# A change to a kernel

A Trainium2 kernel in raw Bass. Each change is traced through the code before it is run; then its result is given, and at the end why.

## The inputs

From the reference program:

~~~python
kernel_name = 'mk_early_fusion_d2_tok_img256_r4_729ce2'
~~~

The reference program's inputs, by name, type and shape:

~~~text
x: float32 [32, 64, 64, 3]
txt: float32 [32, 128, 64]
L0_tok_fc0_w: float32 [3, 32]
L0_tok_fc0_b: float32 [32]
L0_tok_sw0: float32 [32, 32, 20, 20]
L0_tok_cw0: float32 [32, 32]
L0_tok_cb0: float32 [32]
L0_tok_sw1: float32 [32, 32, 20, 20]
L0_tok_cw1: float32 [32, 32]
L0_tok_cb1: float32 [32]
L0_tok_sw2: float32 [32, 32, 20, 20]
L0_tok_cw2: float32 [32, 32]
L0_tok_cb2: float32 [32]
L0_tok_sw3: float32 [32, 32, 20, 20]
L0_tok_cw3: float32 [32, 32]
L0_tok_cb3: float32 [32]
L0_tok_fc1_w: float32 [32, 64]
L0_tok_fc1_b: float32 [64]
L0_tok_fc2_w: float32 [64, 1]
L0_tok_fc2_b: float32 [1]
L0_attn_W_ih: float32 [64, 64]
L0_attn_W_hh: float32 [64, 64]
L0_attn_b_ih: float32 [64]
L0_attn_b_hh: float32 [64]
L0_ffn_gate_w: float32 [64, 8]
L0_ffn_gate_b: float32 [8]
L0_ffn_w1: float32 [8, 64, 256]
L0_ffn_b1: float32 [8, 256]
L0_ffn_w2: float32 [8, 256, 64]
L0_ffn_b2: float32 [8, 64]
L1_attn_Wq: float32 [512, 64]
L1_attn_Wk: float32 [64, 64]
L1_attn_Wv: float32 [64, 64]
L1_attn_Wo: float32 [64, 512]
L1_ffn_Wq_pk: float32 [64, 512]
L1_ffn_pk_keys: float32 [2, 64, 8, 32]
L1_ffn_Wq: float32 [64, 512]
L1_ffn_keys_table: float32 [32768, 64]
L1_ffn_values_table: float32 [32768, 64]
L1_ffn_Wo: float32 [512, 64]
~~~

## The kernel

This version passes the check below. Parts that the changes do not touch are left out, as marked.

~~~python
import numpy as np
import concourse.bass as bass
from concourse import mybir
from contextlib import ExitStack
F32 = mybir.dt.float32
I32 = mybir.dt.int32
U32 = mybir.dt.uint32
ALU = mybir.AluOpType
ACT = mybir.ActivationFunctionType
AX = mybir.AxisListType
B, SIDE, WID, MODES, LAYERS = 32, 64, 32, 20, 4
Q4 = 4
GB = 1
GROUPS = B // (Q4 * GB)
POS = SIDE * SIDE
ROWQ = POS // 512
CHUNKS = MODES // Q4
# ... lines 18 to 20 left out
F_T = ROWQ + CHUNKS
I_T = CHUNKS + ROWQ
T_LAYER = GB * (F_T + I_T)
# ... lines 24 to 26 left out
T_GROUP = LAYERS * T_LAYER + GB * ROWQ
CREDIT = 2
def fourier_constants():
# ... lines 30 to 32 left out
    f1 = np.zeros((2, SIDE, 2, MODES, 2))
    for a in range(2):
        f1[a, :, a, :, 0], f1[a, :, a, :, 1] = cos, -sin
    f2 = np.zeros((SIDE, 2, MODES, 2))
# ... lines 37 to 39 left out
    g3 = np.zeros((MODES, 2, SIDE, 2))
# ... lines 41 to 43 left out
    g4 = np.zeros((2, MODES, 2, 2, SIDE))
# ... lines 45 to 48 left out
SEQ, D = 192, 64
PAIRS = B // 2
TOK = 2 * SEQ
NT3 = TOK // 128
E, FF, CAP = 8, 256, 960
H, TOPK, NK = 8, 16, 64
# ... lines 55 to 60 left out
LOOKUPS = [(h, 4, 0, NC20) for h in (0, 4)] + [(h, 2, 8, NC50) for h in (0, 2, 4, 6)]
# ... lines 62 to 72 left out
def query_pairs():
    at = {}
# ... lines 75 to 82 left out
def number(plan, name, k):
    at = 0
    bank = next(b for n, b, _ in plan if n == name)
    for n, b, c in plan:
        if n == name:
            return bank, at + k
        if b == bank:
            at += c
def total(plan, bank):
    return sum(c for _, b, c in plan if b == bank)
# ... lines 93 to 99 stand in the diff
         "back": [3.5] * 3 + [2.6] * 4 + [2.2] * 3 + [7] * 7 + [4], "keep_x": [2], "rows": [1] * NT3 * H, "ahead": [1] * H, "hold": [1]}
STEPS.update({s + "1": STEPS[s + "0"] for s in ("forward", "mix", "inverse")})
BACK_IN = 3
U1 = 11
def when(section, mark):
    return float(np.interp(mark, range(len(STEPS[section]) + 1), np.cumsum([0] + STEPS[section])))
def weave(engine, chains, begun):
    ends = [sum(when(s, b) - when(s, a) for s, a, b in chain) for chain in chains]
    at = [0.0] * len(chains)
    left = [list(chain) for chain in chains]
    while any(left):
        first = None
# ... lines 112 to 127 left out
def whole(*sections):
    return [(s, 0, len(STEPS[s])) for s in sections]
LAYER_0, LAYER_1 = (tuple(s + str(n) for s in ("forward", "mix", "inverse")) for n in range(2))
def a_round(begin=(), layers=True, end=(), front=True, rows=True, back=True):
    tokenizer = [[*begin, *LAYER_0], ["forward1", "mix1", "inverse1", *end]] if layers else [[], []]
    turned = [("back", 0, BACK_IN)] if back else []
    return ([] if front else [[turned]]) + [
            [turned + whole("rnn", "moe", "att", "pk") if front else [], whole(*tokenizer[0]), whole("hold") + [("rows", 0, U1)] if rows else []],
            [whole("top") if front else [], [("back", BACK_IN, len(STEPS["back"]))] if back else [], whole(*tokenizer[1]),
# ... lines 137 to 143 stand in the diff
    beside = [[whole("rnn", "moe", "att", "pk"), whole(*LAYER_0), [("rows", H, 2 * H)]],
              [whole("top"), whole(*LAYER_1, "tokens"), [("rows", 2 * H, NT3 * H)]],
              [whole("keep_x")]]
    return alone, beside
HALF = POS // 2
def early_fusion(nc, xT, fc0, sw, cwb, fc1, fc2, f1, f2, g3, g4, txt, wrnn, brnn, gw, w1, w2, b2, wq, wk, wv, wot, wpk, keysT, wq5, wo5,
                 table, ident_in, tri_in, iota_in, eight_in, hbase_in, later_in, out):
    tok = nc.dram_tensor("tokens", (B, POS), F32, kind="Internal").ap()
    ctx = ExitStack()
    with ctx:
        sb = lambda n, s, d=F32: ctx.enter_context(nc.sbuf_tensor(n, s, d))
        sem = lambda n: ctx.enter_context(nc.semaphore(n))
        TP = [ctx.enter_context(nc.psum_tensor(f"TP{i}", [128, 512], F32)) for i in range(2)]
        MM = [ctx.enter_context(nc.psum_tensor(f"MM{i}", [128, 512], F32)) for i in range(2)]
        PB = [ctx.enter_context(nc.psum_tensor(f"PB{i}", [128, 512], F32)) for i in range(4)]
        IMG = sb("IMG", [128, GB, POS])
        U = sb("U", [128, SIDE * 2 * MODES])
        COORDS = U[0:Q4 * 3, 0:HALF]
        ROW = U[0:Q4, 0:HALF]
        TURN = sb("TURN", [128, 2, 512])
        FHID = TURN
        SPEC = sb("SPEC", [128, Q4, KWQ])
        SW = sb("SW", [128, 2, HM, SIDE_BY_SIDE * WID])
        CONV = sb("CONV", [128, 129])
        F1, F2, G3, G4 = (sb(n, s) for n, s in (("F1", [128, 80]), ("F2", [128, 40]), ("G3", [40, 128]), ("G4", [80, 128])))
        FW0 = sb("FW0", [Q4 * 3, 128]); FB0 = sb("FB0", [128, 1])
        FW1 = sb("FW1", [128, 2, 128]); FB1 = sb("FB1", [128, 1])
        FW2 = sb("FW2", [128, 2, 4]); FB2 = sb("FB2", [4, 1])
# ... lines 172 to 175 left out
        ID = sb("IDB", [128, 128]); TRI = sb("TRI", [128, 128]); ONES = sb("ONES", [128, 128])
# ... lines 177 to 179 left out
        SEARCH = sb("SEARCH", [128, 1600])
# ... lines 181 to 188 left out
        C50, CI, CR = (SEARCH[:, 400 * n:400 * n + 400].rearrange("p (h c) -> p h c", h=H) for n in range(3))
        FV = sb("FV", [128, H, TOPK]); FP = sb("FP", [128, H, TOPK], U32); PF = sb("PF", [128, H, TOPK]); EQ = SEARCH[:, 800:1600]
        FS = sb("FS", [128, H, TOPK]); S8 = sb("S8", [128, 2, H])
        IDX = sb("IDX", [128, NT3, H, TOPK], I32); WT = sb("WT", [128, NT3, H, TOPK]); XK = sb("XK", [128, NT3, D]); NT2 = sb("NT2", [128, TOK]); NTK = NT2[64:128, :]
        XC = sb("XC", [128, NT3, D]); NTC = NT2[0:64, :]
        GATH = sb("GATH", [128, RING, TOPK, 2 * D]); KV = sb("KV", [128, NT3, 2, H, D])
        Q5 = AREA2[:, :].rearrange("p (c n s q) -> p c n s q", c=H // 2, n=6, s=2); KVT = sb("KVT", [128, H, TOK]); VW = AREA3[:, :].rearrange("p (t h d) -> p t h d", t=NT3, h=H)
        P5 = AREA1[:, 3072:4608].rearrange("p (s h t) -> p s h t", s=2, h=4); NM5 = sb("NM5", [128, 2, 4]); DEN5 = sb("DEN5", [128, 2, 4]); PT = AREA4[:, :].rearrange("p (s n) -> p s n", s=3)
        OUTB = sb("OUTB", [128, NT3, D])
# ... lines 198 to 208 stand in the diff
        passed = {x: sem(f"{x}_passed") for x in ("PE", "DVE", "Pool")}
        block = ctx.enter_context(nc.Block())
        def fence(e):
            e.sem_inc(passed[str(e.engine).split(".")[-1]], 1)
        def event(name, it, k):
            return S[name], (it + 1) * PER[name] + k
# ... lines 215 to 217 left out
        def emptied(kind, it, name, k=0):
            b, n = number(PLANS[kind], name, k)
            return empt[kind, b], (it + 1) * total(PLANS[kind], b) + n + 1
# ... lines 221 to 225 left out
        def credits(e, names, banks=()):
            for n in names: e.sem_inc(S[n], PER[n])
            for k, b in banks:
                e.sem_inc(full[k, b], total(PLANS[k], b)); e.sem_inc(empt[k, b], total(PLANS[k], b))
# ... lines 230 to 243 stand in the diff
                e.dma_start(SW[32 * a:32 * a + 32, n % 2, :, WID * (a % SIDE_BY_SIDE):WID * (a % SIDE_BY_SIDE) + WID],
                            sw[bass.ds((l * CHUNKS + n // 2) * 128 + 32 * a, 32), HM * WID * (n % 2):HM * WID * (n % 2 + 1)].rearrange("i (m o) -> i m o", o=WID)).then_inc(sw_in[n % 2], 16)
        def sp_forward(e, g, l):
            yield 0
            e.wait_ge(mm_full, CREDIT + mm_layer(g, l))
            sp_half(e, l, 0)
            sp_half(e, l, 1)
            e.wait_ge(mm_out, CREDIT + mm_layer(g, l))
# ... lines 252 to 255 left out
        def sp_mix(e, g, l):
            for c in range(1, CHUNKS):
                yield c - 0.8
                e.wait_ge(sw_used, (g * LAYERS + l) * CHUNKS + c)
                sp_half(e, l, 2 * c)
                yield c - 0.4
                e.wait_ge(mm_full, CREDIT + mm_layer(g, l) + GB * F_T + c)
                sp_half(e, l, 2 * c + 1)
        def sp_tokens(e, g):
            for n in range(2 * GB):
# ... lines 266 to 271 stand in the diff
                if n % (ROWQ // 2) == 0:
                    e.wait_ge(coords_in, g * (2 * GB * 16) + 16 * (n // (ROWQ // 2)) + 16)
                c = n % (ROWQ // 2)
                p = mm_slot(e, mm_group(g), n)
                fence(e)
                e.matmul(p[:, :], FW0[:, :], COORDS[:, 512 * c:512 * c + 512], start=True, stop=True).then_inc(mm_full, 1)
        def mm_slot(e, base, n):
            e.wait_ge(mm_out, CREDIT + base + n - 1)
            return MM[n % 2]
        def tp_slot(e, base, n):
            e.wait_ge(tp_out, CREDIT + base + n - 1)
            return TP[n % 2]
        def t_forward(e, g, l, q):
            tb, mb = tp_layer(g, l) + q * F_T, mm_layer(g, l) + q * F_T
            def turn(c):
# ... lines 287 to 289 left out
                m.then_inc(tp_full, 1)
            def along_w(c):
                e.wait_ge(tp_out, CREDIT + tb + c + 1)
# ... lines 293 to 295 left out
                m.then_inc(mm_full, 1)
            yield 0
            if q == 0:
                e.wait_ge(mm_out, CREDIT + mb)
# ... lines 300 to 306 left out
            e.wait_ge(mm_out, CREDIT + mb + ROWQ)
            Uv = U[:, :].rearrange("p (k m) -> p k m", k=MODES)
            def turn2(i):
# ... lines 310 to 312 left out
                m.then_inc(tp_full, 1)
# ... lines 314 to 325 left out
        def t_mix(e, g, l):
            mb = mm_layer(g, l) + GB * F_T
# ... lines 328 to 344 left out
        def t_inverse(e, g, l, q):
            tb = tp_layer(g, l) + GB * F_T + q * I_T
            mb = mm_layer(g, l) + GB * F_T + CHUNKS + q * I_T
# ... lines 348 to 360 left out
            e.wait_ge(mm_out, CREDIT + mb)
# ... lines 362 to 368 left out
            e.wait_ge(mm_out, CREDIT + mb + CHUNKS)
            if q == 0:
                e.wait_ge(conv_in, (g * LAYERS + l) * 128 + 128)
            def turn4(c):
# ... lines 373 to 375 left out
                m.then_inc(tp_full, 1)
            def back_w(c):
                p = mm_slot(e, mb, CHUNKS + c)
                e.matmul(p[:, :], CONV[:, 0:128], IMG[:, q, 512 * c:512 * c + 512], start=True, stop=False, skip_group_check=True)
                e.wait_ge(tp_out, CREDIT + tb + CHUNKS + c + 1)
                for j in range(4):
                    m = e.matmul(p[:, 128 * j:128 * j + 128], TURN[0:80, (CHUNKS + c) % 2, 128 * j:128 * j + 128], G4[:, :], start=False, stop=True, skip_group_check=True)
                m.then_inc(mm_full, 1)
# ... lines 384 to 389 left out
        def t_tokens(e, g):
            mb, tb = mm_last(g), tp_last(g)
            yield 0
            e.wait_ge(mm_out, CREDIT + mb)
            for n in range(GB * ROWQ):
                yield n
                q, c = n // ROWQ, n % ROWQ
                for pr in range(2):
                    p = mm_slot(e, mb, 2 * n + pr)
                    e.matmul(p[:, :], FW1[:, pr, :], IMG[:, q, 512 * c:512 * c + 512], start=True, stop=True).then_inc(mm_full, 1)
                t = tp_slot(e, tb, n)
                yield n + 0.7
                for pr in range(2):
                    e.wait_ge(mm_out, CREDIT + mb + 2 * n + pr + 1)
# ... lines 404 to 409 stand in the diff
        def a_forward(e, g, l, q):
            mb = mm_layer(g, l) + q * F_T
            Uf = U[:, :].rearrange("p (k h r) -> p h k r", k=MODES, r=2)
            for c in range(ROWQ):
# ... lines 414 to 418 left out
        def a_mix(e, g, l):
            mb = mm_layer(g, l) + GB * F_T
# ... lines 421 to 424 left out
        def a_inverse(e, g, l, q):
            mb = mm_layer(g, l) + GB * F_T + CHUNKS + q * I_T
# ... lines 427 to 433 left out
        def a_coords(e, g):
            for n in range(GB * ROWQ):
                yield n + 0.5
                evac(e, mm_group(g), n, IMG[:, n // ROWQ, 512 * (n % ROWQ):512 * (n % ROWQ) + 512], (slice(None), slice(None)), ACT.Identity, bias=FB0[:, :])
        def a_tokens(e, g):
            for n in range(GB * ROWQ):
                yield n + 0.4
# ... lines 441 to 446 stand in the diff
        def swapped(e, base, n, slot, rows):
            e.wait_ge(tp_full, CREDIT + base + n + 1)
            e.tensor_copy(TURN[0:rows, slot, :].rearrange("p (x y c) -> p y x c", x=Q4, y=Q4),
                          TP[n % 2][0:rows, :].rearrange("p (y x c) -> p y x c", x=Q4, y=Q4)).then_inc(tp_out, 1)
        def v_forward(e, g, l, q):
            tb, mb = tp_layer(g, l) + q * F_T, mm_layer(g, l) + q * F_T
            for c in range(ROWQ):
                yield c - 0.3 if c else 0.1
                e.wait_ge(mm_full, CREDIT + mb + c - 1)
                copy(e, tb, c, TURN[:, c % 2, :], 128, 512)
            for i in range(CHUNKS):
                yield ROWQ + i - 0.3 if i else ROWQ + 0.1
                e.wait_ge(mm_full, CREDIT + mb + ROWQ + i - 1)
                swapped(e, tb, ROWQ + i, i % 2, 128)
        def v_inverse(e, g, l, q):
            tb = tp_layer(g, l) + GB * F_T + q * I_T
            mb = mm_layer(g, l) + GB * F_T + CHUNKS + q * I_T
            for i in range(CHUNKS):
                yield i - 0.3 if i else 0.1
                e.wait_ge(mm_full, CREDIT + mb + i - 1)
                swapped(e, tb, i, i % 2, 40)
            for c in range(ROWQ):
                yield CHUNKS + c - 0.3 if c else CHUNKS + 0.1
                e.wait_ge(mm_full, CREDIT + mb + CHUNKS + c - 1)
                copy(e, tb, CHUNKS + c, TURN[0:80, (CHUNKS + c) % 2, :], 80, 512)
        def v_tokens(e, g):
            for n in range(GB * ROWQ):
# ... lines 474 to 499 stand in the diff
                e.dma_start(d, s, **k).then_inc(const_in, 16); n[0] += 1
            e.wait_ge(mask_rows, 2)
            load(WRNN[:, :], wrnn)
            for i in range(2): load(BRNN[64:128, i:i + 1], brnn[i, :].rearrange("(a b) -> a b", b=1))
# ... lines 504 to 513 left out
            for p in range(2):
                for h in range(H):
                    load(KB[32 * (h % 4):32 * (h % 4) + 32, 2 * p + h // 4, 64 * (h % 4):64 * (h % 4) + 64], keysT[(p * H + h) * 32:(p * H + h) * 32 + 32, :])
            assert n[0] == NLOADS, n[0]
        NLOADS = 1 + 2 + 15 + E + 24 + 8 + 16
# ... lines 519 to 525 stand in the diff
                e.dma_start(d, s).then_inc(S["x_in"], 16)
        def sp_back(e, i):
            yield 17.2
            e.wait_ge(*event("out_sb", i, 1))
            e.dma_start(out[bass.ds(i * TOK, TOK), :].rearrange("(t p) d -> p t d", p=128), OUTB[:, :, :]).then_inc(S["stored"], 16)
# ... lines 531 to 537 stand in the diff
                    e.indirect_dma_start(GATH[:, r, k, :], None, table, bass.IndirectOffsetOnAxis(IDX[:, u // H, u % H, k:k + 1], 0)).then_inc(gath[r], 16)
        def bc(ap, n):
            return ap.rearrange("p (t o) -> p t o", o=1).to_broadcast([ap.shape[0], ap.shape[1], n])
        def normalize(e):
            total, var, y, a, half, c = (ST[:, i, :] for i in range(6))
            yield 0
            e.drain()
            e.tensor_reduce(total, X[:, :, :], AX.X, ALU.add); e.drain()
            e.scalar_tensor_tensor(N[:, :, :], bc(total, D), -1.0 / D, X[:, :, :], ALU.mult, ALU.add); e.drain()
            yield 1
            e.tensor_tensor(TMP[:, :, :], N[:, :, :], N[:, :, :], ALU.mult); e.drain()
            e.tensor_reduce(var, TMP[:, :, :], AX.X, ALU.add); e.drain()
            e.tensor_scalar(var, var, 1.0 / D, EPS, ALU.mult, ALU.add); e.drain()
            yield 2
            e.tensor_scalar(a.bitcast(I32), var.bitcast(I32), 1, None, ALU.logical_shift_right)
            e.tensor_scalar(half, var, -0.5, None, ALU.mult); e.drain()
            e.tensor_scalar(y.bitcast(I32), a.bitcast(I32), -1.0, float(0x5F3759DF), ALU.mult, ALU.add); e.drain()
            for k in range(4):
                if k == 1: yield 3
                e.tensor_tensor(c, y, y, ALU.mult); e.drain()
                e.tensor_tensor(c, c, half, ALU.mult); e.drain()
                e.scalar_tensor_tensor(y, c, 1.5, y, ALU.add, ALU.mult); e.drain()
            e.tensor_tensor(N[:, :, :], N[:, :, :], bc(y, D), ALU.mult).then_inc(S["normed"], 1)
        def v_rnn(e, j):
            yield 0
            e.wait_ge(*event("x_in", j, 80))
            fence(e)
            yield from normalize(e)
            yield 7.6
            e.wait_ge(*filled("front", j, "rnn_back"))
            e.tensor_tensor(X[:, :, :], X[:, :, :], PB[2][:, 0:192].rearrange("p (t d) -> p t d", d=D), ALU.add).then_inc(empt["front", 2], 1)
        def v_moe(e, j):
# ... lines 570 to 575 left out
            e.tensor_tensor(LG[:, :, :], L, bc(m, E), ALU.subtract).then_inc(empt["front", 1], 1)
            e.wait_ge(*emptied("front", j, "gate"))
            fence(e)
            e.drain().then_inc(S["shifted"], 1)
# ... lines 580 to 591 left out
            e.tensor_copy(NTR[96:96 + E, :], PB[0][0:E, 0:TOK]).then_inc(empt["front", 0], 1)
            yield 6.5
            e.wait_ge(*filled("front", j, "place"))
            e.tensor_tensor(LG[:, :, :], PB[1][:, 0:24].rearrange("p (t e) -> p t e", e=E), OH[:, :, :], ALU.mult).then_inc(empt["front", 1], 1)
# ... lines 596 to 605 left out
            e.tensor_tensor(Y[:, :, :], PB[1][:, 0:192].rearrange("p (t d) -> p t d", d=D), bc(sc, D), ALU.mult).then_inc(empt["front", 1], 1); e.drain()
# ... lines 607 to 614 left out
        def v_att(e, j):
# ... lines 616 to 626 left out
            def finish(b):
                e.wait_ge(*emptied("front", j, "scoreB", 3 * b + 2)); e.wait_ge(*emptied("front", j, "scoreA", 3 * b + 2))
                e.reciprocal(DEN[:, 12 * b:12 * b + 12], DEN[:, 12 * b:12 * b + 12]); e.drain()
                e.tensor_tensor(WON[:, :, :].rearrange("p (a c) d -> p a c d", a=3),
                                WOT[:, :, :].rearrange("p (a c) d -> p a c d", a=3),
                                DEN[:, 12 * b:12 * b + 12].rearrange("p (a c o) -> p a c o", a=3, o=1).to_broadcast([128, 3, 4, D]),
                                ALU.mult).then_inc(S["rden"], 1)
# ... lines 634 to 636 left out
                e.tensor_copy(Z2[:, :], PB[0][0:64, SEQ:2 * SEQ]).then_inc(empt["front", 0], 1)
            for n in range(12):
# ... lines 639 to 641 left out
                e.tensor_reduce(NM[:, 2 * n:2 * n + 2], PB[bank("front", name)][:, 0:384].rearrange("p (a t) -> p a t", t=SEQ), AX.X, ALU.max, negate=True).then_inc(S["maxed"], 2)
# ... lines 643 to 650 left out
            e.wait_ge(*filled("front", j, "att"))
            e.tensor_tensor(X[:, :, :], X[:, :, :], PB[2][:, 0:192].rearrange("p (t d) -> p t d", d=D), ALU.add).then_inc(empt["front", 2], 1)
# ... lines 653 to 657 left out
                e.tensor_copy(QPK[:, 2 * n + 1, :], PB[3][:, 0:TOK]).then_inc(empt["front", 3], 1)
# ... lines 659 to 661 left out
                e.tensor_copy(SIM[:, t, 1, :], PB[3][:, :]).then_inc(empt["front", 3], 1)
        def v_top(e, j):
            def weights(t):
                e.wait_ge(*event("exp_top", j, t + 1))
                e.tensor_reduce(S8[:, 0, :], FS[:, :, :], AX.X, ALU.add); e.drain()
# ... lines 667 to 729 stand in the diff
        def a_consume(e, i, u):
            yield u
            r = u % RING
            e.wait_ge(gath[r], (i * (NT3 * H // RING) + u // RING + 1) * 16 * TOPK)
            e.wait_ge(*event("kept_wt", i, u // H + 1))
# ... lines 735 to 737 left out
            m.then_inc(S["multiplied"], 1)
        def v_consume(e, i, u):
            yield u + 0.6
            e.wait_ge(*event("multiplied", i, u + 1))
            e.tensor_reduce(KV[:, u // H, :, u % H, :], GATH[:, u % RING, :, :].rearrange("p k (c d) -> p c d k", c=2), AX.X, ALU.add).then_inc(S["gather_free"], 1)
        def v_keep_x(e, j, back, front):
# ... lines 744 to 749 left out
            if front:
                e.wait_ge(*emptied("front", j, "pkT"))
                e.tensor_copy(XK[:, :, :], X[:, :, :])
                e.tensor_copy(NTK[:, :], NT4[:, :])
                e.drain().then_inc(S["kept_x"], 1)
        def v_back(e, i):
            yield 0
            e.drain().then_inc(S["weighted"], 1)
# ... lines 758 to 792 left out
            e.tensor_tensor(OUTB[p, t, :], XC[p, t, :], PB[1][p, 64 * t:64 * t + 64], ALU.add).then_inc(empt["back", 1], 1)
# ... lines 794 to 798 left out
        def kvt_out(e, n):
            t, hh = n // 2, n % 2
            dst = KVT[:, 4 * hh:4 * hh + 4, 128 * t:128 * t + 128]
            src = PB[2 + n % 2][:, :].rearrange("p (h n) -> p h n", n=128)
            return e.tensor_copy(dst, src) if n % 2 else e.activation(dst, src, ACT.Copy)
        def a_rnn(e, j):
            yield 4.4
            e.wait_ge(*filled("front", j, "xT"))
            e.activation(RS[0:64, :, :].rearrange("p a b -> p (a b)"), PB[0][0:64, 0:TOK], ACT.Copy).then_inc(empt["front", 0], 1)
            for s in range(2):
                yield 5.5 + s
                e.wait_ge(*filled("front", j, "rnn", s))
                e.activation(RS[64:128, 1 - s, :], PB[1][64:128, 0:SEQ], ACT.Tanh, bias=BSUM[64:128, :]).then_inc(empt["front", 1], 1)
        def a_moe(e, j):
            yield 4.3
            e.wait_ge(*filled("front", j, "moeT"))
            e.activation(NTR[0:64, :], PB[0][0:64, 0:TOK], ACT.Copy).then_inc(empt["front", 0], 1)
            yield 5
            e.wait_ge(*event("shifted", j, 1))
            e.activation(LE[:, :, :], LG[:, :, :], ACT.Exp).then_inc(S["exped"], 1)
            for n in range(16):
                name = ("hidA", "hidB")[n % 2]
                if n % 2 == 0: yield 6.5 + n // 2
                e.wait_ge(*filled("front", j, name, n // 2))
                e.activation(HID[:, n % 4, :], PB[2 + n % 2][:, 0:TOK], ACT.Relu).then_inc(empt["front", 2 + n % 2], 1)
            yield 7.1 + E
            e.wait_ge(*filled("front", j, "expert"))
            e.activation(YT[:, :], PB[0][0:64, 0:TOK], ACT.Copy).then_inc(empt["front", 0], 1)
        def a_att(e, j):
            yield 4.4
            e.wait_ge(*filled("front", j, "attT"))
            e.activation(NTR[0:64, :], PB[0][0:64, 0:TOK], ACT.Copy).then_inc(empt["front", 0], 1)
            for n in range(5):
                yield 5.5 + n
                e.wait_ge(*filled("front", j, "qkvA", n))
                if n < 4:
                    for dst, src in q_slots(2 * n, PB[2]):
                        ins = e.activation(dst, src, ACT.Copy, scale=float(1 / np.sqrt(np.float32(8))))
                else:
                    ins = e.activation(KT[:, :].rearrange("p (b c o) -> p b c o", b=2, c=3), PB[2][0:64, 0:TOK].rearrange("p (b o c) -> p b c o", b=2, c=3), ACT.Copy)
                ins.then_inc(empt["front", 2], 1)
            for n in range(12):
                yield 10.6 + n // 2
                name = ("scoreA", "scoreB")[n % 2]
                e.wait_ge(*event("maxed", j, 2 * n + 2))
                for a in range(2):
                    ins = e.activation(P[:, 2 * n + a, :], PB[2 + n % 2][:, SEQ * a:SEQ * a + SEQ], ACT.Exp, bias=NM[:, 2 * n + a:2 * n + a + 1], accum_out=DEN[:, 2 * n + a:2 * n + a + 1])
                ins.then_inc(empt["front", 2 + n % 2], 1)
# ... lines 847 to 913 left out
        def q_slots(h, bank):
            src = bank[0:64, 0:TOK].rearrange("p (b s r) -> p b r s", b=2, r=3)
# ... lines 916 to 924 left out
        def t_rnn(e, j):
            yield 4
            if not (isinstance(j, int) and j < 2):
                e.wait_ge(*event("out_sb", j - 3, 1))
                e.wait_ge(*emptied("back", j - 2, "kvA", 2)); e.wait_ge(*emptied("back", j - 2, "kvB", 2))
            t_turn(e, j, "xT", 1)
            yield 4.7
            e.wait_ge(*emptied("front", j, "xT"))
            for s in range(2):
                yield 5 + s
                e.wait_ge(*free("front", j, "rnn", s))
                fence(e)
                e.matmul(PB[1][64:128, 0:SEQ], WRNN[:, :], RS[:, s, :], start=True, stop=True).then_inc(full["front", 1], 1)
            yield 7
            e.wait_ge(*emptied("front", j, "rnn", 1))
            e.wait_ge(*free("front", j, "rnn_back"))
            fence(e)
            i64 = ID[64:128, 64:128]
            e.transpose(PB[2][:, 0:64], RS[64:128, 1, 0:128], i64)
            e.transpose(PB[2][0:64, 64:128], RS[64:128, 1, 128:192], i64)
            e.matmul(PB[2][64:128, 64:128], RS[64:128, 0, 0:64], i64, start=True, stop=True)
            e.transpose(PB[2][:, 128:192], RS[64:128, 0, 64:192], i64).then_inc(full["front", 2], 1)
        def t_moe(e, j):
# ... lines 948 to 1000 left out
        def t_att(e, j):
# ... lines 1002 to 1079 left out
        def t_back(e, i):
# ... lines 1081 to 1117 left out
            def turnp(nb):
                e.wait_ge(*event("scaled5", i, nb + 1))
# ... lines 1120 to 1127 left out
            def outs(nb):
                e.wait_ge(*emptied("back", i, "pt0", nb))
                if nb == 0: e.wait_ge(*emptied("back", i, "vwA", 2))
# ... lines 1131 to 1138 left out
            e.wait_ge(*emptied("back", i, "q5A", 1)); e.wait_ge(*emptied("back", i, "q5B", 1))
            yield 10
            sims(0); sims(1)
            for nb in range(6):
                yield 11 + nb
                if nb < 5: sims(2 * nb + 2); sims(2 * nb + 3)
                yield 11.6 + nb
# ... lines 1146 to 1161 stand in the diff
            run(beside, 0, 1, 2)
            with e.Fori(1, GROUPS - 1) as g:
                run(a_round(begin=("coords",)), 2 * g - 1, g + 1, 0)
                run(a_round(end=("tokens",)), 2 * g, g + 1, 2)
            with e.Fori(2 * GROUPS - 3, PAIRS - 1) as i:
                run(a_round(layers=False), i, GROUPS, None)
            run(a_round(layers=False, front=False), PAIRS - 1, None, None)
            run([[whole("back")]], PAIRS, None, None)
        def units(consume, e, i, lo, hi):
            def steps():
                for u in range(lo, hi): yield from consume(e, i, u)
            return steps
        def first_unit(i):
# ... lines 1175 to 1202 stand in the diff
            def before(e):
                for t in (FW0, FW1, FW2, CONV, KB, ONES, RS, OHS, AREA4, SW, WO5):
                    e.memset(t[:], 1.0 if t is ONES else 0.0).then_inc(zeroed, 1)
            before(e)
# ... lines 1207 to 1209 left out
        def _(e):
            def before(e):
                credits(e, ["normed", "shifted", "one_hot", "maxed", "rden", "shift_top", "kept_idx", "kept_wt", "kept_x", "gather_free", "weighted", "maxed5", "scaled5", "out_sb"],
                        [(k, b) for k in PLANS for b in range(4)])
# ... lines 1214 to 1244 stand in the diff
        g["x"].transpose(0, 3, 1, 2).reshape(B * 3, POS),
        np.concatenate([g["L0_tok_fc0_w"], g["L0_tok_fc0_b"][None]], 0),
        np.stack([g[f"L0_tok_sw{n}"] for n in range(LAYERS)]).reshape(LAYERS, WID, WID, MODES, Q4, CHUNKS)
          .transpose(0, 5, 4, 1, 3, 2).reshape(LAYERS * CHUNKS * 128, MODES * WID),
        np.concatenate([np.concatenate([g[f"L0_tok_cw{n}"].T, g[f"L0_tok_cb{n}"][:, None]], 1) for n in range(LAYERS)], 0),
# ... lines 1250 to 1294 left out
~~~

## The check

Each version is built for the chip and then run in the instruction-level simulator with its race detector on. The run must end, and the outputs must be finite and agree with the reference within bounds. A version can fail by a data race, a semaphore race, a deadlock, NaN or inf, wrong values, a read of memory that it has not written, or a refusal by the build. The simulator fills memory that was never written with NaN and refuses most reads of bytes that still belong to an earlier tile.

## Change 1, to the kernel above

~~~diff
--- before.py
+++ after.py
@@ -93,7 +93,7 @@
 PLANS = {"front": FRONT, "back": BACK}
 TOP_STEPS = 11
 STEPS = {"coords": [2.2] * (GB * ROWQ), "forward0": [1.7] * F_T, "mix0": [5.3] * CHUNKS, "inverse0": [2.8] * CHUNKS + [2.2] * ROWQ,
-         "tokens": [3.5] * (GB * ROWQ),
+         "tokens": [3.5] * (GB * ROWQ), "tokens_a": [2] * ROWQ, "tokens_b": [2] * ROWQ,
          "rnn": [4, 3, 2.5, 2.5, 1.2, 1.2, 1.2, 1.2], "moe": [2, 2.5, 2.5, 2.5, 3, 3, 3] + [4.6] * E + [6],
          "att": [2, 2.5, 2.5, 2.5, 1.5] + [3] * 5 + [3.3] * 6 + [5, 5], "pk": [2, 2.5, 2.5, 2.5, 1.5, 2.5, 2.5, 2.7, 2.7, 2.7],
          "top": [3, 3, 3, 3, 4, 4, 4, 4, 4, 4, 2] * NT3,
@@ -137,7 +137,7 @@
              [("rows", U1, NT3 * H)] if rows else []],
             [whole("keep_x")]]
 def first_rounds():
-    alone = [[whole("rnn", "moe", "att", "pk")],
+    alone = [[whole("rnn", "moe", "att", "pk"), whole("tokens_b")],
              [[("top", 0, TOP_STEPS)], whole("coords") + [("forward0", 0, ROWQ)]],
              [[("top", TOP_STEPS, len(STEPS["top"]))], [("forward0", ROWQ, F_T)] + whole(*LAYER_0[1:], *LAYER_1), whole("hold", "ahead")],
              [whole("keep_x")]]
@@ -198,11 +198,11 @@
         full = {(k, b): sem(f"{k}_full{b}") for k in PLANS for b in range(4)}
         empt = {(k, b): sem(f"{k}_out{b}") for k in PLANS for b in range(4)}
         PER = {"x_in": 80, "normed": 4, "shifted": 1, "exped": 1, "one_hot": 1, "h_kept": 1, "maxed": 24, "masked": 12,
-               "rden": 2, "shift_top": NT3, "exp_top": NT3, "kept_idx": NT3, "kept_wt": NT3, "kept_x": 1,
+               "rden": 2, "shift_top": NT3, "exp_top": NT3, "kept_idx": 2 * NT3, "kept_wt": NT3, "kept_x": 1,
                "gather_free": NT3 * H, "weighted": 1, "maxed5": 12, "scaled5": 6, "out_sb": 1, "stored": 16, "multiplied": NT3 * H}
         S = {n: sem(n) for n in PER}
         gath = [sem(f"gathered{r}") for r in range(RING)]
-        tokenizer_in, const_in, zeroed = sem("tokenizer_weights_in"), sem("mixer_weights_in"), sem("buffers_zeroed"); mask_rows = sem("mask_rows_set")
+        first_in = sem("first_weights_in"); tokenizer_in, const_in, zeroed = sem("tokenizer_weights_in"), sem("mixer_weights_in"), sem("buffers_zeroed"); mask_rows = sem("mask_rows_set")
         sw_used = sem("sw_first_half_used"); coords_in = sem("coords_in"); sw_in = [sem("sw_in0"), sem("sw_in1")]; conv_in = sem("conv_in")
         tp_full = sem("turned"); tp_out = sem("turned_out"); mm_full = sem("multiplied_full"); mm_out = sem("multiplied_out")
         row_out = sem("tokens_stored")
@@ -230,14 +230,16 @@
         tokv = tok.rearrange("b (h w) -> (b h) w", w=D)
         def mm_group(g): return M_GROUP * g
         def mm_layer(g, l): return M_GROUP * g + M_IN + M_LAYER * l
-        def tp_layer(g, l): return T_GROUP * g + T_LAYER * l
+        def tp_group(g): return 0 if isinstance(g, int) and g == 0 else T_GROUP * g + ROWQ
+        def tp_layer(g, l): return tp_group(g) + T_LAYER * l
         def mm_last(g): return M_GROUP * g + M_IN + LAYERS * M_LAYER
-        def tp_last(g): return T_GROUP * g + LAYERS * T_LAYER
+        def tp_last(g): return tp_group(g) + LAYERS * T_LAYER
+        def rows_stored(g): return 16 if isinstance(g, int) and g == 0 else 16 * (2 * g + 2) + 16
         def sp_coords(e, g):
             for n in range(2 * GB):
                 yield ROWQ // 2 * n
                 if n: e.wait_ge(mm_full, CREDIT + mm_group(g) + ROWQ // 2 * n)
-                else: e.wait_ge(row_out, 16 * 2 * GB * g + 16)
+                else: e.wait_ge(row_out, rows_stored(g))
                 e.dma_start(COORDS, xT[bass.ds((g * GB + n // 2) * (Q4 * 3), Q4 * 3), HALF * (n % 2):HALF * (n % 2) + HALF]).then_inc(coords_in, 16)
         def sp_half(e, l, n):
             for a in range(Q4):
@@ -266,6 +268,11 @@
                 yield ROWQ // 2 * (n + 1) - 0.05
                 e.wait_ge(tp_out, CREDIT + tp_last(g) + ROWQ // 2 * (n + 1))
                 e.dma_start(tok[bass.ds((g * GB + n // 2) * Q4, Q4), HALF * (n % 2):HALF * (n % 2) + HALF], ROW).then_inc(row_out, 16)
+        def sp_half_tokens(e, pr):
+            for n in range(2):
+                yield ROWQ // 2 * (n + 1) - 0.05
+                e.wait_ge(tp_out, CREDIT + tp_last(0) + ROWQ * pr + ROWQ // 2 * (n + 1))
+                e.dma_start(tok[2 * pr:2 * pr + 2, HALF * n:HALF * n + HALF], ROW[0:2, :]).then_inc(row_out, 16)
         def t_coords(e, g):
             for n in range(GB * ROWQ):
                 yield n
@@ -404,6 +411,22 @@
                     fence(e)
                     m = e.matmul(t[0:4, :], FW2[:, pr, :], FHID[:, pr, :], start=(pr == 0), stop=(pr == 1))
                 m.then_inc(tp_full, 1)
+        def t_half_tokens(e, pr):
+            mb, tb, n0 = mm_last(0), tp_last(0), ROWQ * pr
+            def first(c):
+                p = mm_slot(e, mb, n0 + c)
+                e.matmul(p[:, :], FW1[:, pr, :], IMG[:, 0, 512 * c:512 * c + 512], start=True, stop=True).then_inc(mm_full, 1)
+            yield 0
+            e.wait_ge(mm_out, CREDIT + mb + n0)
+            first(0)
+            for c in range(ROWQ):
+                yield c
+                if c + 1 < ROWQ: first(c + 1)
+                yield c + 0.7
+                t = tp_slot(e, tb, n0 + c)
+                e.wait_ge(mm_out, CREDIT + mb + n0 + c + 1)
+                fence(e)
+                e.matmul(t[0:2, :], FW2[:, pr, 2 * pr:2 * pr + 2], FHID[:, c % 2, :], start=True, stop=True).then_inc(tp_full, 1)
         def evac(e, base, n, dst, src, func=ACT.Copy, **kw):
             e.wait_ge(mm_full, CREDIT + base + n + 1)
             e.activation(dst, MM[n % 2][src] if not callable(src) else src(MM[n % 2]), func, **kw).then_inc(mm_out, 1)
@@ -441,6 +464,11 @@
                 for pr in range(2):
                     e.wait_ge(tp_full, CREDIT + tp_last(g) + n)
                     evac(e, mm_last(g), 2 * n + pr, FHID[:, pr, :], (slice(None), slice(None)), ACT.Gelu, bias=FB1[:, :])
+        def a_half_tokens(e, pr):
+            for c in range(ROWQ):
+                yield c + 0.4
+                e.wait_ge(tp_full, CREDIT + tp_last(0) + ROWQ * pr + c - 1)
+                evac(e, mm_last(0), ROWQ * pr + c, FHID[:, c % 2, :], (slice(None), slice(None)), ACT.Gelu, bias=FB1[:, :])
         def copy(e, base, n, dst, rows, cols):
             e.wait_ge(tp_full, CREDIT + base + n + 1)
             e.tensor_copy(dst, TP[n % 2][0:rows, 0:cols]).then_inc(tp_out, 1)
@@ -474,26 +502,38 @@
                 yield n + 0.9
                 e.wait_ge(tp_full, CREDIT + tp_last(g) + n + 1)
                 if n % (ROWQ // 2) == 0:
-                    e.wait_ge(row_out, 16 * (2 * GB * g + n // (ROWQ // 2)) + 16)
+                    e.wait_ge(row_out, rows_stored(g) + 16 * (n // (ROWQ // 2)))
                 c = n % (ROWQ // 2)
                 e.tensor_scalar(ROW[:, 512 * c:512 * c + 512], TP[n % 2][0:4, :], FB2[:, :], None, ALU.add).then_inc(tp_out, 1)
+        def v_half_tokens(e, pr):
+            for c in range(ROWQ):
+                yield c + 0.9
+                n = ROWQ * pr + c
+                e.wait_ge(tp_full, CREDIT + tp_last(0) + n + 1)
+                if c % (ROWQ // 2) == 0:
+                    e.wait_ge(row_out, 16 * (n // (ROWQ // 2)) + 16)
+                k = c % (ROWQ // 2)
+                e.tensor_scalar(ROW[0:2, 512 * k:512 * k + 512], TP[n % 2][0:2, :], FB2[0:2, :], None, ALU.add).then_inc(tp_out, 1)
         def sp_setup(e):
             credits(e, ["x_in", "stored"])
             e.sem_inc(row_out, 16)
-            e.wait_ge(zeroed, 11)
+            e.wait_ge(zeroed, 1)
+            for a in range(Q4):
+                e.dma_start(FW0[3 * a:3 * a + 3, 32 * a:32 * a + 32], fc0[0:3, :]).then_inc(first_in, 16)
+                e.dma_start(FB0[32 * a:32 * a + 32, :], fc0[3, :].rearrange("(a b) -> a b", b=1)).then_inc(first_in, 16)
+        def sp_constants(e):
+            e.wait_ge(zeroed, 3)
             def load(d, s, **k):
                 e.dma_start(d, s, **k).then_inc(tokenizer_in, 16)
+            for d, s in ((ID, ident_in), (F1, f1), (F2, f2), (G3, g3), (G4, g4)):
+                load(d[:, :], s)
             for a in range(Q4):
-                load(FW0[3 * a:3 * a + 3, 32 * a:32 * a + 32], fc0[0:3, :])
-                load(FB0[32 * a:32 * a + 32, :], fc0[3, :].rearrange("(a b) -> a b", b=1))
                 load(FW1[32 * a:32 * a + 32, a // 2, 64 * (a % 2):64 * (a % 2) + 64], fc1[0:WID, :])
                 load(FW2[64 * (a % 2):64 * (a % 2) + 64, a // 2, a:a + 1], fc2[0:64, :])
                 load(FB2[a:a + 1, :], fc2[64:65, :])
             for a in range(2):
                 load(FB1[64 * a:64 * a + 64, :], fc1[WID, :].rearrange("(a b) -> a b", b=1))
-            for d, s in ((F1, f1), (F2, f2), (G3, g3), (G4, g4), (ID, ident_in)):
-                load(d[:, :], s)
-        N_TOKENIZER = 5 * Q4 + 2 + 5
+        N_TOKENIZER = 3 * Q4 + 2 + 5
         def sp_mixers(e):
             n = [0]
             def load(d, s, **k):
@@ -519,7 +559,7 @@
         def sp_front(e, j, g):
             yield 0
             e.wait_ge(*event("kept_x", j - 1, 1))
-            e.wait_ge(row_out, 16 * 2 * GB * g + 16)
+            e.wait_ge(row_out, 48 if isinstance(j, int) and j == 0 else rows_stored(g))
             for d, s in ((X[0:64, 0, :], tokv[bass.ds(j * 128, 64), :]), (X[64:128, 0, :], txt[bass.ds(j * 256, 64), :]),
                          (X[0:64, 1, :], txt[bass.ds(j * 256 + 64, 64), :]), (X[64:128, 1, :], tokv[bass.ds(j * 128 + 64, 64), :]),
                          (X[:, 2, :], txt[bass.ds(j * 256 + 128, 128), :])):
@@ -531,7 +571,7 @@
         def pool_gather(e, i):
             for u in range(NT3 * H):
                 r = u % RING
-                if u % H == 0: e.wait_ge(*event("kept_idx", i, u // H + 1))
+                if u % 4 == 0: e.wait_ge(*event("kept_idx", i, u // 4 + 1))
                 e.wait_ge(*event("gather_free", i, u + 1 - RING))
                 fence(e)
                 for k in range(TOPK):
@@ -667,63 +707,75 @@
                 e.reciprocal(S8[:, 1, :], S8[:, 0, :]); e.drain()
                 e.tensor_tensor(WT[:, t, :, :], FS[:, :, :], S8[:, 1, :].rearrange("p (h o) -> p h o", o=1).to_broadcast([128, H, TOPK]), ALU.mult)
                 e.drain().then_inc(S["kept_wt"], 1)
-            for t in range(NT3):
-                yield TOP_STEPS * t
-                e.wait_ge(*emptied("front", j, "simA", t))
-                fence(e)
-                lists = [(p, h) for p in range(2) for h in range(H)]
+            def search(t, h0, h1, at0, f):
+                heads = slice(h0, h1)
+                nh8 = h1 - h0
+                lists = [(p, h) for p in range(2) for h in range(h0, h1)]
                 e.drain()
                 for p, h in lists: e.max(V16[:, p, h, 0:8], SIM[:, t, p, 64 * h:64 * h + 64])
                 e.drain()
                 for p, h in lists:
-                    if h == 0: yield TOP_STEPS * t + 1 + p
+                    if h == h0: yield at0 + f * (1 + p)
                     e.match_replace(SIMR[:, p, 64 * h:64 * h + 64], V16[:, p, h, 0:8], SIM[:, t, p, 64 * h:64 * h + 64], -FMAX)
                     e.max_index(I16[:, p, h, 0:8], V16[:, p, h, 0:8], SIM[:, t, p, 64 * h:64 * h + 64])
-                yield TOP_STEPS * t + 3
+                yield at0 + f * 3
                 if t: weights(t - 1)
                 e.drain()
                 for p, h in lists: e.max(V16[:, p, h, 8:16], SIMR[:, p, 64 * h:64 * h + 64])
                 e.drain()
                 for p, h in lists: e.max_index(I16[:, p, h, 8:16], V16[:, p, h, 8:16], SIMR[:, p, 64 * h:64 * h + 64])
                 e.drain()
-                yield TOP_STEPS * t + 4
-                e.tensor_copy(IF[:, :, :, :].rearrange("p a h k -> p (a h k)"), I16[:, :, :, :].rearrange("p a h k -> p (a h k)")); e.drain()
-                e.tensor_scalar(IF[:, 1, :, :], IF[:, 1, :, :], float(NK), None, ALU.mult); e.drain()
-                e.tensor_tensor(IF[:, 1, :, :], IF[:, 1, :, :], HBASE[:, :].rearrange("p (h o) -> p h o", o=1).to_broadcast([128, H, TOPK]), ALU.add); e.drain()
+                yield at0 + f * 4
+                for p in range(2):
+                    e.tensor_copy(IF[:, p, heads, :], I16[:, p, heads, :])
+                e.drain()
+                e.tensor_scalar(IF[:, 1, heads, :], IF[:, 1, heads, :], float(NK), None, ALU.mult); e.drain()
+                e.tensor_tensor(IF[:, 1, heads, :], IF[:, 1, heads, :], HBASE[:, heads].rearrange("p (h o) -> p h o", o=1).to_broadcast([128, nh8, TOPK]), ALU.add); e.drain()
                 for src, dst in ((V16, C50), (IF, CI)):
                     at = 0
                     for r0, n, r1, m in CANDIDATES:
-                        e.tensor_tensor(dst[:, :, at:at + n * m], src[:, 0, :, r0:r0 + n].to_broadcast([128, H, m]) if n == 1 else src[:, 0, :, r0:r0 + n],
-                                        src[:, 1, :, r1:r1 + m].to_broadcast([128, H, n]) if m == 1 and n > 1 else src[:, 1, :, r1:r1 + m], ALU.add)
+                        e.tensor_tensor(dst[:, heads, at:at + n * m], src[:, 0, heads, r0:r0 + n].to_broadcast([128, nh8, m]) if n == 1 else src[:, 0, heads, r0:r0 + n],
+                                        src[:, 1, heads, r1:r1 + m].to_broadcast([128, nh8, n]) if m == 1 and n > 1 else src[:, 1, heads, r1:r1 + m], ALU.add)
                         at += n * m
-                yield TOP_STEPS * t + 5
+                yield at0 + f * 5
                 e.drain()
-                for h in range(H): e.max(FV[:, h, 0:8], C50[:, h, :])
+                for h in range(h0, h1): e.max(FV[:, h, 0:8], C50[:, h, :])
                 e.drain()
-                for h in range(H):
+                for h in range(h0, h1):
                     e.match_replace(CR[:, h, :], FV[:, h, 0:8], C50[:, h, :], -FMAX)
                     e.max_index(FP[:, h, 0:8], FV[:, h, 0:8], C50[:, h, :])
                 e.drain()
-                for h in range(H): e.max(FV[:, h, 8:16], CR[:, h, :])
+                for h in range(h0, h1): e.max(FV[:, h, 8:16], CR[:, h, :])
                 e.drain()
-                for h in range(H): e.max_index(FP[:, h, 8:16], FV[:, h, 8:16], CR[:, h, :])
-                e.tensor_tensor(FS[:, :, :], FV[:, :, :], FV[:, :, 0:1].to_broadcast([128, H, TOPK]), ALU.subtract); e.drain().then_inc(S["shift_top"], 1)
-                yield TOP_STEPS * t + 5.5
-                e.tensor_copy(PF[:, :, :], FP[:, :, :]); e.drain()
-                for g, (h0, nh, k0, nc) in enumerate(LOOKUPS):
-                    yield TOP_STEPS * t + 6 + g * 4 / len(LOOKUPS)
+                for h in range(h0, h1): e.max_index(FP[:, h, 8:16], FV[:, h, 8:16], CR[:, h, :])
+                e.tensor_tensor(FS[:, heads, :], FV[:, heads, :], FV[:, heads, 0:1].to_broadcast([128, nh8, TOPK]), ALU.subtract); e.drain()
+                if h1 == H: e.drain().then_inc(S["shift_top"], 1)
+                yield at0 + f * 5.5
+                e.tensor_copy(PF[:, heads, :], FP[:, heads, :]); e.drain()
+                lookups = [k for k in LOOKUPS if h0 <= k[0] < h1]
+                for g, (q0, nh, k0, nc) in enumerate(lookups):
+                    yield at0 + f * (6 + g * 4 / len(lookups))
                     hit = EQ[:, 0:nh * 8 * nc].rearrange("p (h k c) -> p h k c", h=nh, k=8)
-                    place = PF[:, h0:h0 + nh, k0:k0 + 8]
+                    place = PF[:, q0:q0 + nh, k0:k0 + 8]
                     e.tensor_tensor(hit, IOTA[:, 0:nc].rearrange("p (a b c) -> p a b c", a=1, b=1).to_broadcast([128, nh, 8, nc]),
                                     place.rearrange("p h (k o) -> p h k o", o=1).to_broadcast([128, nh, 8, nc]), ALU.is_equal)
                     e.drain()
-                    e.tensor_tensor(hit, hit, CI[:, h0:h0 + nh, 0:nc].rearrange("p h (o c) -> p h o c", o=1).to_broadcast([128, nh, 8, nc]), ALU.mult)
-                    yield TOP_STEPS * t + 6 + (g + 0.6) * 4 / len(LOOKUPS)
+                    e.tensor_tensor(hit, hit, CI[:, q0:q0 + nh, 0:nc].rearrange("p h (o c) -> p h o c", o=1).to_broadcast([128, nh, 8, nc]), ALU.mult)
+                    yield at0 + f * (6 + (g + 0.6) * 4 / len(lookups))
                     e.drain()
                     e.tensor_reduce(place, hit, AX.X, ALU.add); e.drain()
-                yield TOP_STEPS * t + 10
-                e.tensor_copy(IDX[:, t, :, :], PF[:, :, :])
-                e.drain().then_inc(S["kept_idx"], 1)
+                yield at0 + f * 10
+                e.tensor_copy(IDX[:, t, heads, :], PF[:, heads, :])
+                e.drain().then_inc(S["kept_idx"], 1 if nh8 < H else 2)
+            for t in range(NT3):
+                yield TOP_STEPS * t
+                e.wait_ge(*emptied("front", j, "simA", t))
+                fence(e)
+                if t == 0 and isinstance(j, int) and j == 0:
+                    yield from search(t, 0, H // 2, TOP_STEPS * t, 0.5)
+                    yield from search(t, H // 2, H, TOP_STEPS * (t + 0.5), 0.5)
+                else:
+                    yield from search(t, 0, H, TOP_STEPS * t, 1)
                 if t == NT3 - 1:
                     yield TOP_STEPS * NT3 - 0.1
                     weights(t)
@@ -1146,16 +1198,17 @@
                 turnp(nb)
                 yield 11.9 + nb
                 outs(nb)
-        def rounds(e, sections, mixers, loads=lambda e: None):
+        def rounds(e, sections, mixers, loads=lambda e: None, constants=lambda e: None):
             def run(windows, i, g, l):
                 engine, begun = sections(e, i - 1, i, i + 1, g, l), {}
                 for chains in windows:
                     weave(engine, chains, begun)
             run([[whole("coords")]], 0, 0, None)
-            loads(e)
+            constants(e)
             with e.Fori(0, LAYERS // 2) as l:
                 run([[whole(*LAYER_0, *LAYER_1)]], 0, 0, 2 * l)
-            run([[whole("tokens")]], 0, 0, None)
+            loads(e)
+            run([[whole("tokens_a")]], 0, 0, None)
             mixers(e)
             alone, beside = first_rounds()
             run(alone, -1, 1, 0)
@@ -1175,28 +1228,28 @@
             return H if isinstance(i, int) and i == 0 else 0
         def QUEUE(e, k, i, j, g, l):
             return {"coords": lambda: sp_coords(e, g), "forward0": lambda: sp_forward(e, g, l), "forward1": lambda: sp_forward(e, g, l + 1), "mix0": lambda: sp_mix(e, g, l), "mix1": lambda: sp_mix(e, g, l + 1),
-                    "tokens": lambda: sp_tokens(e, g), "rnn": lambda: sp_front(e, j, g), "back": lambda: sp_back(e, k)}
+                    "tokens": lambda: sp_tokens(e, g), "tokens_a": lambda: sp_half_tokens(e, 0), "tokens_b": lambda: sp_half_tokens(e, 1), "rnn": lambda: sp_front(e, j, g), "back": lambda: sp_back(e, k)}
         def TENSOR(e, k, i, j, g, l):
             return {"coords": lambda: t_coords(e, g), "forward0": lambda: t_forward(e, g, l, 0), "forward1": lambda: t_forward(e, g, l + 1, 0),
                     "mix0": lambda: t_mix(e, g, l), "mix1": lambda: t_mix(e, g, l + 1), "inverse0": lambda: t_inverse(e, g, l, 0), "inverse1": lambda: t_inverse(e, g, l + 1, 0),
-                    "tokens": lambda: t_tokens(e, g), "rnn": lambda: t_rnn(e, j), "moe": lambda: t_moe(e, j), "att": lambda: t_att(e, j),
+                    "tokens": lambda: t_tokens(e, g), "tokens_a": lambda: t_half_tokens(e, 0), "tokens_b": lambda: t_half_tokens(e, 1), "rnn": lambda: t_rnn(e, j), "moe": lambda: t_moe(e, j), "att": lambda: t_att(e, j),
                     "pk": lambda: t_pk(e, j), "back": lambda: t_back(e, k)}
         def SCALAR(e, k, i, j, g, l):
             return {"coords": lambda: a_coords(e, g), "forward0": lambda: a_forward(e, g, l, 0), "forward1": lambda: a_forward(e, g, l + 1, 0),
                     "mix0": lambda: a_mix(e, g, l), "mix1": lambda: a_mix(e, g, l + 1), "inverse0": lambda: a_inverse(e, g, l, 0), "inverse1": lambda: a_inverse(e, g, l + 1, 0),
-                    "tokens": lambda: a_tokens(e, g), "rnn": lambda: a_rnn(e, j), "moe": lambda: a_moe(e, j), "att": lambda: a_att(e, j),
+                    "tokens": lambda: a_tokens(e, g), "tokens_a": lambda: a_half_tokens(e, 0), "tokens_b": lambda: a_half_tokens(e, 1), "rnn": lambda: a_rnn(e, j), "moe": lambda: a_moe(e, j), "att": lambda: a_att(e, j),
                     "pk": lambda: a_pk(e, j), "top": lambda: a_top(e, j), "back": lambda: a_back(e, k),
                     "rows": units(a_consume, e, i, first_unit(i), NT3 * H), "ahead": units(a_consume, e, j, 0, H)}
         def VECTOR(e, k, i, j, g, l):
             return {"forward0": lambda: v_forward(e, g, l, 0), "forward1": lambda: v_forward(e, g, l + 1, 0),
                     "inverse0": lambda: v_inverse(e, g, l, 0), "inverse1": lambda: v_inverse(e, g, l + 1, 0),
-                    "tokens": lambda: v_tokens(e, g), "rnn": lambda: v_rnn(e, j), "moe": lambda: v_moe(e, j), "att": lambda: v_att(e, j),
+                    "tokens": lambda: v_tokens(e, g), "tokens_a": lambda: v_half_tokens(e, 0), "tokens_b": lambda: v_half_tokens(e, 1), "rnn": lambda: v_rnn(e, j), "moe": lambda: v_moe(e, j), "att": lambda: v_att(e, j),
                     "pk": lambda: v_pk(e, j), "top": lambda: v_top(e, j), "back": lambda: v_back(e, k), "keep_x": lambda: v_keep_x(e, j, not isinstance(i, int) or i >= 0, not isinstance(i, int) or i < PAIRS - 1),
                     "rows": units(v_consume, e, i, first_unit(i), NT3 * H), "ahead": units(v_consume, e, j, 0, H)}
         @block.sync
         def _(e):
             sp_setup(e)
-            rounds(e, QUEUE, lambda e: None, sp_mixers)
+            rounds(e, QUEUE, lambda e: None, sp_mixers, sp_constants)
             e.wait_ge(*event("stored", PAIRS - 1, 16))
         @block.gpsimd
         def _(e):
@@ -1214,31 +1267,36 @@
                 e.sem_inc(tp_out, CREDIT); e.sem_inc(tp_full, CREDIT)
                 e.memset(W1[64:96, :], 0.0).then_inc(mask_rows, 1); e.memset(W1[96:96 + E, :], -1e38).then_inc(mask_rows, 1)
                 e.memset(NTR[64:96, :], 0.0); e.drain(); e.memset(NTR[64:65, :], 1.0); e.memset(NEG[:, :], -FMAX); e.memset(PICK[:, :], 0.0); e.drain(); e.memset(PICK[0:64, 0:1], D ** -0.5); e.memset(PICK[64:128, 1:2], D ** -0.5); e.memset(BIG[:, 0:1], 1e4); e.memset(BIG[:, 1:2], -1e4)
+            def constants(e):
                 e.wait_ge(tokenizer_in, 16 * N_TOKENIZER)
             def mixers(e):
                 e.wait_ge(const_in, 16 * NLOADS)
                 e.tensor_tensor(BSUM[64:128, :], BRNN[64:128, 0:1], BRNN[64:128, 1:2], ALU.add)
                 e.drain().then_inc(zeroed, 1)
             before(e)
-            rounds(e, VECTOR, mixers)
+            rounds(e, VECTOR, mixers, constants=constants)
         @block.scalar
         def _(e):
             def before(e):
                 credits(e, ["exped", "exp_top", "multiplied"])
                 e.sem_inc(mm_out, CREDIT); e.sem_inc(mm_full, CREDIT)
+                e.wait_ge(first_in, 16 * 2 * Q4)
+            def constants(e):
                 e.wait_ge(tokenizer_in, 16 * N_TOKENIZER); e.wait_ge(zeroed, 11)
             def mixers(e):
                 e.wait_ge(const_in, 16 * NLOADS); e.wait_ge(zeroed, 12)
             before(e)
-            rounds(e, SCALAR, mixers)
+            rounds(e, SCALAR, mixers, constants=constants)
         @block.tensor
         def _(e):
             def before(e):
+                e.wait_ge(first_in, 16 * 2 * Q4)
+            def constants(e):
                 e.wait_ge(tokenizer_in, 16 * N_TOKENIZER); e.wait_ge(zeroed, 11)
             def mixers(e):
                 e.wait_ge(const_in, 16 * NLOADS); e.wait_ge(zeroed, 12)
             before(e)
-            rounds(e, TENSOR, mixers)
+            rounds(e, TENSOR, mixers, constants=constants)
 def layouts(inputs):
     g = {n: np.asarray(a) for n, a in inputs.items()}
     return [
~~~

### Trace

1. The hunks, in order.
- STEPS gains "tokens_a", "tokens_b"; `alone` weaves "tokens_b" beside pair 0's front.
- PER "kept_idx" becomes `2 * NT3`; new semaphore `first_in`.
- `tp_group`, `rows_stored` renumber tp_full/tp_out and row_out; `sp_coords` uses `rows_stored`.
- New `sp/t/a/v_half_tokens`: MM, TP, FHID (=TURN), ROW (=U), tok.
- `v_tokens`, `sp_front`: new row_out targets.
- `sp_setup` split: FW0/FB0 on `first_in` after `zeroed` 1; `sp_constants` after `zeroed` 3; N_TOKENIZER 19.
- `pool_gather` waits kept_idx every 4 units; `v_top` wrapped in `search`, halved for j=0, t=0.
- `rounds`: `constants` after coords, `loads` after the layer loop, "tokens_a" replaces "tokens".
- The engines' `before` blocks wait `first_in`; the old waits move to `constants`.

2. TP numbering. ROWQ=8, F_T=I_T=13, T_LAYER=26, T_GROUP=112. Group 0 now turns 104+16=120 times; `tp_group(1)`=112+8=120, agreeing. The Fori trips have symbolic g+1≥2 and take the general formula. MM: 16 slots for tokens before and after, so M_GROUP holds.

3. row_out. Credit 16. Group 0 stores four times: 32, 48, 64, 80. `rows_stored(1)`=16·4+16=80; group 1 adds two, 112=`rows_stored(2)`. `v_half_tokens` waits 16, 32, 48, 64 at n=0, 4, 8, 12: the first is the credit, each later one the store of the previous ROW contents. Each store needs tp_out from vector writes issued after the previous store's full count, so one store is in flight at a time. `sp_front` j=0 waits 48: tok rows 0, 1, which are tokv rows 0..127, exactly what it reads. j=1 runs with g=1 in `beside`: 80, covering rows 2, 3. Counts agree.

4. Half-token pipeline. mb+n0+c slots alternate `MM[n % 2]`; n0=0 or 8 keeps parity with c. `first(c + 1)` waits mm_out ≥ CREDIT+mb+n0+c, the evacuation of slot c-1, same bank. `a_half_tokens` writes `FHID[:, c % 2]` after tp_full ≥ CREDIT+base+c-1, the matmul c-2 that read it. The second matmul waits the evacuation c. For c=0, pr=0: the last TURN readers are `back_w` matmuls, ahead of `first(0)` on TensorE; the Trainium skill page "PSUM — Partial Sum Buffer" states matmuls complete in program order, and the evacuation waits mm_full. The ring closes at c=0, 4 and 7 alike.

5. Values of the half tokens. `FW2[:, pr, 2*pr:2*pr+2]` holds fc2 for images a=2pr (rows 0:64), 2pr+1 (rows 64:128); other entries zero from the memset. Output partitions 0:2. FB2 rows all carry `fc2[64:65]`, so `FB2[0:2]` serves both pairs. Correct arithmetic.

6. kept_idx. Per pair: 1+1+2+2=6 for j=0, 2·3=6 otherwise. The gather waits u//4+1: u=0→1, u=4→2, u=8→3, u=20→6. For normal tiles the count jumps 0→2→4→6, so targets 1, 3, 5 are passed by an increment of 2; the same instruction meets them on every schedule, and the indices are written. No hang.

7. Split search. C50, CI, CR and EQ share SEARCH; `EQ = SEARCH[:, 800:1600]` overlaps CR, not C50 or CI; CI (400:800) for heads 0..3 is written before its lookups. Lookups h0=0,h1=4: (0,4),(0,2),(2,2); second half: (4,4),(4,2),(6,2). `weights(t - 1)` is skipped at t=0, so not run twice. shift_top fires once, at h1==H. SIMR, I16, IF definitions are left out. Nothing fails in the printed lines.

8. ROW against coords. tokens_b reads IMG and writes ROW while front runs; coords of group 1 waits row_out 80 before overwriting U, and `a_coords` follows `a_half_tokens` on ScalarE and mm_full. Ordered.

9. Moved setup waits. TensorE: `first_in` 128 = 8 DMAs; FW0's memset precedes the loads through `zeroed` 1. N_TOKENIZER: 5+3·4+2=19, agreeing. CONV and SW memsets against SP loads: SP waits only `zeroed` 3 now; previously 11. `sp_forward` waits `mm_full` ≥ CREDIT+mm_layer(0,0), i.e. all coords matmuls, then `sp_half` writes SW.

10. Does anything order `sp_half(e, 0, 0)` after the SW memset? The Pool list is `FW0, FW1, FW2, CONV, KB, ONES, RS, OHS, AREA4, SW, WO5`; SW is the tenth. SP has waited `zeroed` ≥ 3. The coords matmuls are issued by TensorE after `first_in` and `coords_in` only; its `zeroed` 11 wait sits in `constants`, after the coords section. mm_full reaching CREDIT+M_IN (eight coords matmuls) therefore carries knowledge of `zeroed` 1 only. Those matmuls also wait mm_out from `a_coords`, and ScalarE too waits `zeroed` 11 only after coords. So the DMA into `SW[32a:32a+32, 0, ...]` at l=0 and the memset `SW[:]` are two writes with no chain between them. In the passing code `e.wait_ge(zeroed, 11)` in `sp_setup` supplied it; that wait was removed.

11. Could M_IN be larger than the coords count? `mm_layer(g,0)=M_GROUP*g+M_IN`, and `t_forward` starts at mb=mm_layer; coords gives GB·ROWQ=8 increments from `mm_group`, so M_IN=8. The order inside `weave` for SP: "forward0" first, `yield 0`, then the wait and both `sp_half` calls, nothing earlier. The next wait, `mm_out` ≥ CREDIT+8, is met by `a_coords` alone, so the CONV load presumably behind it (lines 252 to 255 left out) has the same gap against memset four. Lines 1207 and 1208 are Pool's and cannot order SP after Pool without a wait on SP.

12. Is the gap also real in time? Coords needs several DMAs of about 2 µs each, while ten memsets, SW at 2·10·SIDE_BY_SIDE·32 fp32 per partition, take some microseconds; the memset may finish first, but the race detector judges ordering by semaphores, not by time. If the memset lands late it zeroes weights.

13. `sp_mixers` now runs after the layer loop; SP has by then waited mm_full values from layer matmuls issued after TensorE's `zeroed` 11, so KB and WO5 loads are ordered transitively. const_in is waited in `mixers`. Also `zeroed` ≥ 1 and ≥ 3: memset increments come from one Pool queue, on completion; the twelfth comes far later. The FB0 read by ScalarE is covered by `first_in`. VectorE's `tokenizer_in` wait precedes its first FB2 use.

14. Weighing. Renumbering, the half-token pipeline and the split search close. The SW load at group 0, layer 0 writes bytes the GpSimd memset also writes, with only `zeroed` ≥ 3 seen by SP and only `zeroed` ≥ 1 inherited through mm_full. It is met at the very start, on every schedule, ahead of any possible semaphore complaint about kept_idx targets. The forecast is a data race on SW (and likely CONV).

Verdict before the run: it fails with a data race (chance of passing: 10 in 100).

### Result

The version failed with a data race.

~~~text
RaceCondition: Single-core race (core 0)
WRITE(SW) without proper synchronization with prior op WRITE(SW) which is Pool instruction #14, but this WRITE is only synchronized with Pool instructions through #7. The current op is SDMA packets on HWDGE queue of SP (qSPDynamicHW) engines 0,1,2,3,4,5,6,7,8,9,10,11,12,13,14,15 (#29 on engine 0).
Prior Instruction I-1563 :  PL Memset out=[dt.float32@SW_set:[[2560, 128], [1, 2560]]] mode=Const constant=0  update:S[buffers_zeroed]++1
Current Instruction I-108 :  SP DMACopy out=[dt.float32@SW_set:[[2560, 32], [128, 10], [1, 32]], R64[SP_bcreg0_lo:SP_bcreg0_hi]] in=[dt.float32@in_sw_set:R[SP_tmp_106][[640, 32], [32, 10], [1, 32]], R64[SP_bcreg0_lo:SP_bcreg0_hi]] queue=qSPDynamicHW mode=Copy oob_is_err=True cce_op=AluOpType.bypass single_packet=False ant_dge_precooked=True  update:S[sw_in0]+=16
~~~

## Trying a fix

Step 10 found it: Pool #14 is SW, memset ten; #7, seven earlier, is FW2, memset three, all that `zeroed` 3 covers. SP needs `zeroed` 11 before the layer loop. Ending `sp_constants` with it keeps the early loads and also covers CONV (likely, step 11), KB and WO5.

~~~diff
--- before.py
+++ after.py
@@ -534,4 +534,5 @@
             for a in range(2):
                 load(FB1[64 * a:64 * a + 64, :], fc1[WID, :].rearrange("(a b) -> a b", b=1))
+            e.wait_ge(zeroed, 11)
         N_TOKENIZER = 3 * Q4 + 2 + 5
         def sp_mixers(e):
~~~

SP now waits for all eleven memsets before `sp_half` writes SW. The printed memsets wait for nothing, so no cycle appears, and VectorE's twelfth increment follows `const_in`, whose loads follow this wait. No count or space total changes. The first run stopped at layer 0, so a second fault could still hide in tokens_b beside the front or in the split search; their printed counts close, which makes a pass likely. Chance of passing: 82 in 100.

The patched version passed the check.

The run confirms that SP's wait cures the race; the patched version was not run on a chip. "SP needs `zeroed` 11" asks one too many for SW: 10 covers it; 11 adds only the WO5 memset. KB and WO5 loads were already ordered through `mm_full`, as step 13 argues. The CONV cover and the place of the WO5 loads rest on left-out lines. SP can no longer start layer 0's `sp_half` before all eleven memsets; the early loads stay.

## Why change 1 failed

A write to bytes that another engine wrote earlier is safe only behind a semaphore chain or a barrier that covers the earlier write. The Trainium skill page "Trainium Architecture — The Big Picture" gives the rule: engines synchronize only through semaphores, and unsynchronized access to the same memory is a real hazard. Before the change, SP's own wait in `sp_setup` stood ahead of all weight loads. On a chip nothing stops the memset from landing after the DMA and zeroing spectral weights; whether the timing allows it is not run.

The trace in hindsight. Step 10 decided it, and step 9 led there by asking what SP still waits for. The last item of step 1 is too wide: only the ScalarE and TensorE `before` blocks wait `first_in`, and VectorE's does not.

Step 11 rested on left-out lines for M_IN=8 and for the CONV load; the message stops at SW and does not name CONV. Steps 2 and 7 leaned on left-out definitions (M_GROUP, SIMR, I16, IF). The patched version keeps the renumbering, the half tokens, the split search and the kept_idx increments of 2, and the check accepts them together.

To carry over. When a setup wait on a counted memset semaphore is lowered or moved later, list every buffer in the memset sequence with its position, and check that each later access to it by a DMA or another engine is issued behind a wait for at least that count, directly or through an engine that had already waited for it.
